# A change to a kernel

A Trainium2 kernel in raw Bass. Each change is traced through the code before it is run; then its result is given, and at the end why.

## The inputs

The reference program's inputs, by name, type and shape:

~~~text
x: float32 [8, 256, 512]
ctx_2048: float32 [8, 256, 512]
g_xattn: float32 [2]
g_ffn: float32 [2]
L0_xattn_w: float32 [512]
L0_xattn_u: float32 [512]
L0_ffn_W1: float32 [2048, 512]
L0_ffn_W2: float32 [512, 2048]
L0_ffn_W3: float32 [2048, 512]
L1_xattn_time_decay: float32 [512]
L1_xattn_time_first: float32 [512]
L1_ffn_gate_w: float32 [8, 512]
L1_ffn_w1: float32 [8, 1024, 512]
L1_ffn_w2: float32 [8, 512, 1024]
L1_ffn_w3: float32 [8, 1024, 512]
~~~

## The kernel

This version passes the check below. Parts that the changes do not touch are left out, as marked.

~~~python
from contextlib import ExitStack
import concourse.bass as bass
from concourse import mybir
F32 = mybir.dt.float32
F16 = mybir.dt.float16
I32 = mybir.dt.int32
ALU = mybir.AluOpType
ACT = mybir.ActivationFunctionType
AX = mybir.AxisListType.X
P = 128
BATCH, T, D = 8, 256, 512
TOK = BATCH * T
NT = 512
NG = TOK // NT
NB = NT // T
C = D // P
W = C * NT
H = 2048
J = H // P
E, I = 8, 1024
IC = I // P
TILES = NT // P
# ... lines 23 to 27 left out
SLOTS = 2 * TOK // P + E - 1
SPARE = (SLOTS - 2 * TOK // P) * P
LIST = E * TOK + SPARE + P
EXPERT = 2 * C * I + IC * D
# ... lines 32 to 38 stand in the diff
    if _g + 1 < NG:
        BRANCHES.append(("pre", _g + 1))
    if _g >= 1:
        BRANCHES.append(("post", _g - 1))
BRANCHES.append(("post", NG - 1))
NORMS = [(k, g, i) for k, g in BRANCHES for i in range(2 if k == "pre" else 1)]
BESIDE = [[("pre", 1, "sums")], [("pre", 1, "norm")], [("pre", 1, "exps"), ("post", -2, "rank")], [("pre", 1, "scan")],
          [("pre", 1, "den")], [("pre", 1, "mix")], [("pre", 1, "sums2")], [("pre", 1, "norm2")],
# ... lines 47 to 54 stand in the diff
    return BRANCHES.index((kind, g))
def norm_index(kind, g, i):
    return NORMS.index((kind, g, i))
# ... lines 58 to 65 stand in the diff
    with ctx:
        def sb(name, shape, dt):
            return ctx.enter_context(nc.sbuf_tensor(name, shape, dt))
        def sem(name):
            return ctx.enter_context(nc.semaphore(name))
        xn_rows = nc.dram_tensor("xn_rows", (TOK + P, D), F32).ap()
        e16 = nc.dram_tensor("e16", (NU * P, 2 * U), F16).ap()
        row_list = nc.dram_tensor("row_list", (LIST, 2), I32).ap()
        weights = sb("weights", [P, 2 * EXPERT], F32)
        w16 = weights[:, :].bitcast(F16)
        n1 = 2 * C * H
        w1s = w16[:, 0:n1].rearrange("p (s c h) -> p s c h", s=2, c=C)
        w3s = w16[:, n1:2 * n1].rearrange("p (s c h) -> p s c h", s=2, c=C)
        w2s = w16[:, 2 * n1:2 * n1 + 2 * J * D].rearrange("p (s j d) -> p s j d", s=2, j=J)
        X = sb("X", [P, 3, C, NT], F32)
        V = sb("V", [P, W], F32)
        K = sb("K", [P, W], F32)
        E1 = sb("E1", [P, W], F32)
        E2 = sb("E2", [P, W], F32)
        SPs = sb("SPs", [P, W], F32)
        SQs = sb("SQs", [P, W], F32)
        xs = sb("xs", [P, 2, 2, C, NT], F16)
# ... lines 88 to 100 left out
        hads = sb("hads", [P, 2, P], F16)
        onesm = sb("onesm", [P, P], F32)
# ... lines 103 to 105 left out
        gw = sb("gw", [P, C, E], F32)
        gsum = sb("gsum", [P, E], F32)
# ... lines 108 to 122 left out
        sl = sb("sl", [P, 4, SLOTS + 1], F32)
        sle = work[:, 0:(SLOTS + 1) * E].rearrange("p (s e) -> p s e", e=E)
        table = sb("table", [P, 4, SLOTS + 1], I32)
        idxt = sb("idxt", [P, 2, 2], I32)
        outl = sb("outl", [P, 2, 2], I32)
        starts = sb("starts", [P, E], I32)
        PS = ctx.enter_context(nc.psum_tensor("PS", [P, 8, NT], F32))
# ... lines 130 to 136 stand in the diff
            lg_done tr_done xt_done raw_done tvar_done tr0_done xn_done x3_out xn_out d_done ex_done
            asg_done rank_done pos_done scat_done cum_done count_done table_done
            idx_in rows_in xT_done xT_used xTl_done up_done act_done slot_down aT_done aT_used aTl_done unit_hi unit_lo
            y_ready gathers g1_done sil_done sig_steps vchain achain gchain""".split()
# ... lines 141 to 147 stand in the diff
        row_s = [sem(f"rows_in{n}") for n in range(2)]
        ysto = [sem(f"y_store{n}") for n in range(2)]
        out_s = [sem(f"out_in{n}") for n in range(2)]
        entry_w = entry[:, :, :, :].bitcast(F32)
        outl_w = outl[:, :, :].bitcast(F32)
        xg = lambda g: X[:, g % 3, :, :].rearrange("p c n -> p (c n)")
        ch = lambda t, c: t[:, c * NT:(c + 1) * NT]
        seq = lambda t: t[:, :].rearrange("p (a t) -> p a t", t=T)
        later = lambda t: seq(t)[:, :, 1:T]
        before = lambda t: seq(t)[:, :, 0:T - 1]
        wide = lambda t: t.rearrange("p (o n) -> p o n", o=1).to_broadcast([P, C, NT])
        cn = lambda t: t.rearrange("p (c n) -> p c n", c=C)
        M_, MSQ, VAR, RS = (E1[:, n * NT:(n + 1) * NT] for n in range(4))
        wstage = work[:, :]
        qstage = [X[:, 1 + n, :, :].rearrange("p c n -> p (c n)") for n in range(2)]
        qtmp = xs[:, 1, :, :, :].rearrange("p a c n -> p (a c n)").bitcast(F32)
        NW, NQ = 2 * C, 4
        def w_dst(u, half):
            return (w1s, w3s)[u // C][:, half, u % C, :]
# ... lines 167 to 169 left out
        CONSTS = [(hads[:, :, :], had), (idn[:, :], ident), (tris[:, :], tri), (ones1[:, :], ones16),
                  (entry[:, :, :, :], tok_id), (ebs[:, :], ebase), (dsc[:, :], desc), (blk[:, :], blocks),
                  (sno[:, :], slot_no), (gw[:, :, :], gate_t)]
        posts_before = lambda b: sum(kind == "post" for kind, _ in BRANCHES[:b])
# ... lines 174 to 181 left out
        def _(sp):
            sp.dma_start(vec[:, :, :], vecs).then_inc(s["hot_in"], 16)
            sp.dma_start(gn[:, :], gains).then_inc(s["hot_in"], 16)
            sp.dma_start(onesm[:, :], ones_mean).then_inc(s["hot_in"], 16)
            sp.dma_start(xg(0), x_cm[0, :, :]).then_inc(x_in[0], 16)
            sp.dma_start(V[:, :], ctx_cm[0, :, :]).then_inc(s["v_in"], 16)
            def load_w(u):
                if u >= 1:
                    sp.wait_ge(s["w_lo"], u)
                sp.dma_start(wstage, (w1t, w3t)[u // C][:, u % C, :]).then_inc(s["w_in"], 16)
            def load_q(u):
                if u >= 2:
                    sp.wait_ge(s["q_lo"], u - 1)
                sp.dma_start(qstage[u % 2], w2t[:, 4 * u:4 * u + 4, :].rearrange("p j d -> p (j d)")).then_inc(q_in[u % 2], 16)
# ... lines 196 to 198 left out
            for t, a in CONSTS:
                sp.dma_start(t, a).then_inc(s["const_in"], 16)
            for item in [x for x in PROLOGUE if isinstance(x, tuple)]:
                if item[0] == "w" and item[1] + 1 < NW:
                    load_w(item[1] + 1)
                if item[0] == "q" and item[1] + 2 < NQ:
                    load_q(item[1] + 2)
            sp.dma_start(row_list.rearrange("(p n) o -> p (n o)", p=P), spare_rows).then_inc(s["spare_in"], 16)
            sp.dma_start(xn_rows[TOK:TOK + P, :], zero_rows).then_inc(s["spare_in"], 16)
            sp.dma_start(out[TOK:TOK + P, :], zero_rows).then_inc(s["spare_in"], 16)
            def load_unit(u, par):
                sp.dma_start(raw[:, par, :], ew[bass.ds(u * P, P), :]).then_inc(unit_in[par], 16)
            def store_unit(u, par):
                sp.wait_ge(s["unit_lo"], u + 1)
                sp.dma_start(e16[bass.ds(u * P, P), :], halves[:, par, :, :].rearrange("p s n -> p (s n)")).then_inc(unit_out[par], 16)
            sp.wait_ge(s["w_lo"], NW)
            load_unit(0, 0)
            load_unit(1, 1)
            with sp.Fori(0, NU // 2 - 1, 1) as m:
                for par in range(2):
                    store_unit(2 * m + par, par)
                    load_unit(2 * m + 2 + par, par)
            for par in range(2):
                store_unit(NU - 2 + par, par)
# ... lines 223 to 239 stand in the diff
            def link(ins):
                chain[0] += 1
                ins.then_inc(s["gchain"], 1)
                gp.wait_ge(s["gchain"], chain[0])
            def butterflies(u):
                a = qstage[u % 2]
                gp.wait_ge(q_in[u % 2], 16 * (u // 2 + 1))
                b4 = qtmp.rearrange("p (b a d) -> p b a d", b=2, a=2)
                a4 = a.rearrange("p (b a d) -> p b a d", b=2, a=2)
                link(gp.tensor_tensor(b4[:, :, 0, :], a4[:, :, 0, :], a4[:, :, 1, :], ADD))
                link(gp.tensor_tensor(b4[:, :, 1, :], a4[:, :, 0, :], a4[:, :, 1, :], SUB))
                link(gp.tensor_tensor(a[:, 0:2 * D], qtmp[:, 0:2 * D], qtmp[:, 2 * D:4 * D], ADD))
                gp.tensor_tensor(a[:, 2 * D:4 * D], qtmp[:, 0:2 * D], qtmp[:, 2 * D:4 * D], SUB).then_inc(s["q_bf"], 1)
                gp.wait_ge(s["q_bf"], u + 1)
            def xsum(kind, g, second):
                b, n = branch_index(kind, g), norm_index(kind, g, int(second))
                if b + second:
# ... lines 257 to 270 stand in the diff
                gp.wait_ge(s["e2_done"], b + 1)
                gp.tensor_tensor(K[:, :], E1[:, :], V[:, :], MUL).then_inc(s["ev1_done"], 1)
                gp.wait_ge(s["q_done"], b + 1)
                gp.wait_ge(s["ev1_done"], b + 1)
                gp.tensor_tensor(E1[:, :], E2[:, :], V[:, :], MUL).then_inc(s["ev2_done"], 1)
            def scatter(g):
                gp.wait_ge(s["spare_in"], 48)
                gp.wait_ge(s["pos_done"], g + 1)
                gp.wait_ge(s["const_in"], 16 * len(CONSTS))
                for i in range(g * TILES, (g + 1) * TILES):
                    for k in range(2):
                        gp.indirect_dma_start(row_list, bass.IndirectOffsetOnAxis(ap=pos[:, k, i:i + 1], axis=0),
                                              entry[:, k, i, :], None).then_inc(s["scat_done"], 16)
# ... lines 284 to 300 stand in the diff
                        run(*step)
            for step in EPILOGUE:
                run(*step)
            gp.wait_ge(s["table_done"], 1)
            gp.wait_ge(s["scat_done"], 16 * 2 * TOK // P)
            gp.wait_ge(s["xn_out"], 16 * NG)
            gp.wait_ge(s["wkv_done"], len(BRANCHES))
            def first_row(i):
                return gp.value_load(table[0:1, 2, bass.ds(i, 1)], min_val=0, max_val=LIST - P)
            def load_list(i, n, par):
                gp.dma_start(idxt[:, par, :], row_list[bass.ds(first_row(i), P), :]).then_inc(idx_s[par], 16)
            def load_out_list(i, par):
                gp.dma_start(outl[:, par, :], row_list[bass.ds(first_row(i), P), :]).then_inc(out_s[par], 16)
            def gather(i, n, par):
                gp.wait_ge(idx_s[par], 16 * n)
                gp.sem_inc(s["gathers"], 1)
                gp.indirect_dma_start(grow[par], None, xn_rows, bass.IndirectOffsetOnAxis(ap=idxt[:, par, 0:1], axis=0)).then_inc(row_s[par], 16)
            def add_out(i, n, par, last=False):
                if not (isinstance(i, int) and i == 0):
# ... lines 320 to 325 left out
                gp.indirect_dma_start(out, bass.IndirectOffsetOnAxis(ap=outl[:, par, 0:1], axis=0), yt[par], None, compute_op=ADD).then_inc(ysto[par], 16)
            gp.wait_ge(s["x3_out"], 16 * NG)
# ... lines 328 to 351 left out
        def _(act):
            chain = [0]
            def link(ins):
                chain[0] += 1
                ins.then_inc(s["achain"], 1)
                act.wait_ge(s["achain"], chain[0])
# ... lines 358 to 368 left out
            def unit_high(u):
                act.wait_ge(unit_in[u % 2], 16 * (u // 2 + 1))
                if u >= 2:
                    act.wait_ge(unit_out[u % 2], 16 * (u // 2))
                act.activation(halves[:, u % 2, 0, :], raw[:, u % 2, :], ACT.Copy, scale=SW).then_inc(s["unit_hi"], 1)
            def w_high(u):
                act.wait_ge(s["w_in"], 16 * (u + 1))
                act.activation(w_dst(u, 0), wstage, ACT.Copy, scale=SW).then_inc(s["w_hi"], 1)
            def q_high(u):
                act.wait_ge(s["q_bf"], u + 1)
                act.activation(q_dst(u, 0), qstage[u % 2], ACT.Copy, scale=SW).then_inc(s["q_hi"], 1)
            def had_high(jj):
                act.wait_ge(s["had_out"], jj + 1)
                for a in range(4):
                    ins = act.activation(w2s[:, 0, 4 * a + jj, :], bank(OUT0 + a), ACT.Copy, scale=float(H) ** -0.5)
                ins.then_inc(s["had_hi"], 1)
            def run(kind, g, step):
                b = branch_index(kind, g)
                layer = 0 if kind == "pre" else 1
                second = step.endswith("2")
                if step in ("sums", "sums2", "norm", "norm2"):
                    n = norm_index(kind, g, int(second))
                if step in ("sums", "sums2"):
                    if second:
                        act.wait_ge(s["wkv_done"], b + 1)
                    else:
                        if b >= 1:
                            act.wait_ge(s["wkv_done"], b)
                        if kind == "pre":
                            act.wait_ge(x_in[g % 3], 16 * (g // 3 + 1))
                        else:
                            act.wait_ge(s["resid_done"], g + 1)
                    act.activation(SPs[:, :], xg(g), ACT.Square).then_inc(s["sq_done"], 1)
                    if second:
                        load_v(b + 1)
                elif step in ("norm", "norm2"):
                    if posts_before(b):
                        act.wait_ge(s["x3_out"], 16 * posts_before(b))
                    act.wait_ge(s["stat_done"], n + 1)
                    act.activation(M_, bank(S0), ACT.Copy)
                    act.activation(MSQ, bank(S0), ACT.Square).then_inc(s["msq_done"], 1)
                    act.wait_ge(s["var_done"], n + 1)
                    link(act.activation(RS, VAR, ACT.Ln, bias=eps[:, 0:1]))
                    act.activation(RS, RS, ACT.Exp, scale=-0.5).then_inc(s["r0_done"], 1)
                elif step == "low":
                    act.wait_ge(s["k_done"], norm_index(kind, g, 1) + 1)
                    if g >= 2:
                        act.wait_ge(s["b_done"], J * (g - 1))
                    act.activation(xs[:, g % 2, 0, :, :].rearrange("p c n -> p (c n)"), K[:, :], ACT.Copy).then_inc(s["xh_done"], 1)
                elif step == "exps":
                    n = norm_index(kind, g, 0)
                    act.wait_ge(s["k_done"], n + 1)
# ... lines 421 to 426 left out
                elif step == "den":
                    act.wait_ge(s["den_done"], b + 1)
                    act.wait_ge(s["ev2_done"], b + 1)
                    link(act.activation(later(E2), later(K), ACT.Ln))
                    act.activation(later(E2), later(E2), ACT.Exp, scale=-1.0).then_inc(s["rec_done"], 1)
                elif step == "rows":
                    load_v(b + 1)
                    for i in range(TILES):
                        act.wait_ge(s["tr_done"], TILES * g + i + 1)
                        act.activation(E1[:, i * D:(i + 1) * D], bank(S0 + i % 2), ACT.Copy).then_inc(s["xt_done"], 1)
                    if g + 3 < NG:
                        act.dma_start(xg(g + 3), x_cm[g + 3, :, :]).then_inc(x_in[g % 3], 16)
                    act.wait_ge(s["xt_done"], TILES * (g + 1))
                    act.dma_start(out[g * NT:(g + 1) * NT, :].rearrange("(i p) d -> p i d", p=P), cn(E1[:, :])).then_inc(s["x3_out"], 16)
                elif step == "gate":
# ... lines 442 to 448 left out
                    act.dma_start(xn_rows[g * NT:(g + 1) * NT, :].rearrange("(i p) d -> p i d", p=P), cn(K[:, :])).then_inc(s["xn_out"], 16)
            def chunk(g, j):
                n = J * g + j
                units = slot_units(g, j)
                unit_high(units[0])
# ... lines 454 to 456 left out
                link(act.activation(sg[:, j % 2, :], bank(ABANK), ACT.Exp, scale=-1.0 / (SW * SX)))
                link(act.activation(sg[:, j % 2, :], sg[:, j % 2, :], ACT.Ln, bias=one[:, 0:1]))
                act.activation(sg[:, j % 2, :], sg[:, j % 2, :], ACT.Exp, scale=-1.0).then_inc(s["sig_done"], 1)
                unit_high(units[1])
                if n >= 2:
# ... lines 462 to 478 stand in the diff
                    for step in steps_beside(g, j):
                        run(*step)
            for step in EPILOGUE:
                run(*step)
            h1 = PS[:, 0:2, :].rearrange("p b n -> p (b n)")
            def block(i, par):
# ... lines 485 to 494 left out
                if not (isinstance(i, int) and i == 0):
                    act.wait_ge(s["slot_down"], i)
                act.activation(aTt[par][:, 0, :, :], aTp, ACT.Copy).then_inc(s["aT_used"], 1)
            act.wait_ge(s["xn_out"], 16 * NG)
# ... lines 499 to 505 left out
        def _(ve):
            chain = [0]
            def link(ins):
                chain[0] += 1
                ins.then_inc(s["vchain"], 1)
                ve.wait_ge(s["vchain"], chain[0])
# ... lines 512 to 515 left out
            for lay in range(2):
                link(ve.tensor_scalar(nm[:, lay, :], vec[:, 1 + 2 * lay, :], 0.0, -1.0, MAXO, MUL))
                link(ve.tensor_tensor(um[:, lay, :], vec[:, 1 + 2 * lay, :], nm[:, lay, :], ADD))
# ... lines 519 to 523 left out
            def newton(r, tmp, var, scale):
                link(ve.tensor_tensor(tmp, r, r, MUL))
                link(ve.scalar_tensor_tensor(tmp, var, EPS, tmp, ADD, MUL))
                link(ve.tensor_scalar(tmp, tmp, -0.5 * scale, 1.5 * scale, MUL, ADD))
                link(ve.tensor_tensor(tmp, tmp, r, MUL))
            def run(kind, g, step):
                b = branch_index(kind, g)
                layer = 0 if kind == "pre" else 1
# ... lines 532 to 558 stand in the diff
                            c = a // NB
                            t = slice(a * T, (a + 1) * T)
                            ins = ve.tensor_tensor_scan(dst[:, t], dec[:, layer, c:c + 1].to_broadcast([P, T]), src[:, t], 0.0, MUL, ADD)
                        last(ins)
# ... lines 563 to 580 stand in the diff
                    ve.scalar_tensor_tensor(xg(g), E1[:, :], sc[:, layer:layer + 1], xg(g), MUL, ADD).then_inc(s["wkv_done"], 1)
                    ve.wait_ge(s["wkv_done"], b + 1)
                elif step == "rows":
                    ve.wait_ge(s["lg_done"], g + 1)
                    ve.tensor_copy(q[0][:, :, :], bank(S1)[:, 0:TILES * E].rearrange("p (i e) -> p i e", e=E)).then_inc(s["raw_done"], 1)
                    for i in range(TILES):
                        ve.wait_ge(s["xt_done"], TILES * g + i + 1)
                        link(ve.bn_stats(st[:, i, :], E1[:, i * D:(i + 1) * D]))
# ... lines 589 to 591 left out
                elif step == "gate":
                    ve.wait_ge(s["tr0_done"], g + 1)
                    newton(rt[:, 0, :], rt[:, 1, :], mv[:, :, 1], 1.0)
                    for i in range(TILES):
                        ins = ve.tensor_scalar(K[:, i * D:(i + 1) * D], E1[:, i * D:(i + 1) * D], mv[:, i, 0:1], rt[:, 1, i:i + 1], SUB, MUL)
                    ins.then_inc(s["xn_done"], 1)
                    wide_e = lambda t: t.rearrange("p (i o) -> p i o", o=1).to_broadcast([P, TILES, E])
                    wide_i = lambda t: t.rearrange("p (o e) -> p o e", o=1).to_broadcast([P, TILES, E])
# ... lines 600 to 610 left out
                    ve.wait_ge(s["const_in"], 16 * len(CONSTS))
# ... lines 612 to 621 left out
                    ve.tensor_tensor(f, oh1, oh2, ADD).then_inc(s["d_done"], 1)
# ... lines 623 to 628 left out
                    for k, (d, keep) in enumerate(((d1, keep1), (d2, keep2))):
                        tt(d, d, keep, MUL)
                        link(ve.tensor_reduce(sm, d, AX, ADD))
                        link(ve.reciprocal(sm, sm))
                        link(ve.tensor_scalar(entry_w[:, k, g * TILES:(g + 1) * TILES, 1], sm, sc[:, 3:4], None, MUL))
                elif step == "rank":
                    ve.wait_ge(s["rank_done"], g + 1)
                    rk = bank(S0)[:, 0:TILES * E].rearrange("p (i e) -> p i e", e=E)
                    wide_i = lambda t: t.rearrange("p (o e) -> p o e", o=1).to_broadcast([P, TILES, E])
                    _, oh1, oh2, _, _, _, _, _, f, tmp = (t[:, :, :] for t in q)
                    link(ve.tensor_tensor(f, rk, wide_i(ebs[:, :]), ADD))
                    for k, oh in enumerate((oh1, oh2)):
                        link(ve.tensor_tensor(tmp, oh, f, MUL))
                        link(ve.tensor_reduce(r4[3][:, :], tmp, AX, ADD))
                        ins = ve.tensor_copy(pos[:, k, g * TILES:(g + 1) * TILES], r4[3][:, :])
                        if k == 0:
# ... lines 645 to 650 stand in the diff
            def chunk(g, j):
                n = J * g + j
                units = slot_units(g, j)
                unit_low(units[0])
                ve.wait_ge(s["sig_done"], n + 1)
                ve.tensor_tensor(sg[:, j % 2, :], bank(ABANK), sg[:, j % 2, :], MUL).then_inc(s["s_done"], 1)
                ve.wait_ge(s["b_done"], n + 1)
                ve.wait_ge(s["s_done"], n + 1)
                ve.scalar_tensor_tensor(sg[:, j % 2, :], sg[:, j % 2, :], SH / (SW * SX) ** 2, bank(BBANK), MUL, MUL).then_inc(s["hid_done"], 1)
# ... lines 660 to 666 stand in the diff
                    ins = ve.scalar_tensor_tensor(X[:, g % 3, c, :], bank(OUT0 + c), sc[:, 2:3], X[:, g % 3, c, :], MUL, ADD)
# ... lines 668 to 692 stand in the diff
                for j in range(J):
                    chunk(g, j)
                    for step in steps_beside(g, j):
                        run(*step)
            resid(NG - 1)
            for step in EPILOGUE:
                run(*step)
            ve.tensor_copy(a16[:, 0, 0, :], cum[:, :]).then_inc(s["cum_done"], 1)
            ve.wait_ge(s["count_done"], 1)
            link(ve.tensor_copy(cnt[:, 0, :], bank(S1)[:, 0:E]))
            wide16 = cnt[:, 0, :].rearrange("p (e o) -> p e o", o=1).to_broadcast([P, E, 16])
            link(ve.tensor_tensor(cmp16[:, :, :], wide16, blk[:, :].rearrange("p (o j) -> p o j", o=1).to_broadcast([P, E, 16]), ALU.is_gt))
            link(ve.tensor_reduce(cnt[:, 1, :], cmp16[:, :, :], AX, ADD))
            link(ve.memset(cnt[:, 3, :], 1.0))
            link(ve.tensor_tensor_scan(cnt[:, 2, :], cnt[:, 3, :], cnt[:, 1, :], 0.0, MUL, ADD))
            link(ve.tensor_scalar(cnt[:, 4, :], cnt[:, 2, :], 1.0, None, ADD))
            link(ve.tensor_copy(starts[:, :], cnt[:, 4, :]))
            sno3 = sno[:, :].rearrange("p (s o) -> p s o", o=1).to_broadcast([P, SLOTS + 1, E])
            cum3 = cnt[:, 2, :].rearrange("p (o e) -> p o e", o=1).to_broadcast([P, SLOTS + 1, E])
            link(ve.tensor_tensor(sle[:, :, :], sno3, cum3, ALU.is_ge))
            link(ve.tensor_reduce(sl[:, 0, :], sle[:, :, :], AX, ADD))
            link(ve.tensor_tensor(sle[:, :, :], sle[:, :, :], cum3, MUL))
            link(ve.tensor_reduce(sl[:, 1, :], sle[:, :, :], AX, MAXO))
            link(ve.tensor_tensor(sl[:, 2, :], sno[:, :], sl[:, 1, :], SUB))
            link(ve.tensor_scalar(sl[:, 2, :], sl[:, 2, :], float(P), None, MUL))
            link(ve.scalar_tensor_tensor(sl[:, 2, :], sl[:, 0, :], float(TOK), sl[:, 2, :], MUL, ADD))
# ... lines 719 to 725 stand in the diff
                link(ve.scalar_tensor_tensor(sl[:, 1, :], sl[:, 0, :], float(e), sl[:, 1, :], ALU.is_equal, ADD))
            link(ve.tensor_scalar(sl[:, 1, :], sl[:, 1, :], float(2 * EXPERT), None, MUL))
            ve.tensor_copy(table[:, 1, :], sl[:, 1, :]).then_inc(s["table_done"], 1)
            h1 = PS[:, 0:2, :].rearrange("p b n -> p (b n)")
            h3 = PS[:, 2:4, :].rearrange("p b n -> p (b n)")
            def hidden(i):
# ... lines 732 to 734 left out
                if not (isinstance(i, int) and i == 0):
                    ve.wait_ge(s["aT_done"], i)
                ve.scalar_tensor_tensor(sil[1], sil[0], SH / (SW * SX) ** 2, h3, MUL, MUL).then_inc(s["act_done"], 1)
            def rows_low(i, par):
                ve.wait_ge(s["xT_used"], i + 1)
                ve.scalar_tensor_tensor(xTt[par][:, 1, :, :], xTp, SX, xTt[par][:, 0, :, :], MUL, SUB).then_inc(s["xTl_done"], 1)
            def hidden_low(i, par):
                ve.wait_ge(s["aT_used"], i + 1)
                ve.tensor_tensor(aTt[par][:, 1, :, :], aTp, aTt[par][:, 0, :, :], SUB).then_inc(s["aTl_done"], 1)
            def evac_y(i, n, par):
                ve.wait_ge(s["slot_down"], i + 2)
                ve.wait_ge(out_s[par], 16 * n)
                ve.tensor_scalar(yt[par], bank(7), outl_w[:, par, 1:2], None, MUL).then_inc(s["y_ready"], 1)
# ... lines 748 to 758 left out
            with ve.Fori(1, (SLOTS - 1) // 2, 1) as m:
# ... lines 760 to 769 left out
        def _(te):
            PAIRS = ((0, 0), (0, 1), (1, 0))
            def run(kind, g, step):
                b = branch_index(kind, g)
                second = step.endswith("2")
# ... lines 775 to 781 stand in the diff
                    te.matmul(bank(S0), onesm[:, :], E2[:, 2 * NT:3 * NT], start=True, stop=True)
                    te.matmul(bank(S1), onesm[:, :], E2[:, 3 * NT:4 * NT], start=True, stop=True).then_inc(s["stat_done"], 1)
                elif step == "rows":
                    te.wait_ge(s["wkv_done"], b + 1)
                    te.wait_ge(s["gw_ready"], 1)
                    xv = X[:, g % 3, :, :]
                    for i in range(TILES):
                        for c in range(C):
                            ins = te.matmul(bank(S1)[:, i * E:(i + 1) * E], xv[:, c, i * P:(i + 1) * P], gw[:, c, :], start=(c == 0), stop=(c == C - 1))
                    ins.then_inc(s["lg_done"], 1)
                    for i in range(TILES):
                        if i == 1:
                            te.wait_ge(s["raw_done"], g + 1)
                        if i >= 2:
                            te.wait_ge(s["xt_done"], TILES * g + i - 1)
                        for c in range(C):
                            ins = te.transpose(bank(S0 + i % 2)[:, c * P:(c + 1) * P], xv[:, c, i * P:(i + 1) * P], idn[:, :])
                        ins.then_inc(s["tr_done"], 1)
                elif step == "rank":
                    te.wait_ge(s["asg_done"], g + 1)
                    te.wait_ge(s["var_done"], norms_taken[0])
                    te.wait_ge(s["xt_done"], TILES * (g + 1))
                    for i in range(TILES):
                        o = bank(S0)[:, i * E:(i + 1) * E]
                        te.matmul(o, tris[:, :], a16[:, 0, i, :], start=True, stop=False)
                        ins = te.matmul(o, ones1[:, :], a16[:, 1, i, :], start=False, stop=True)
                    ins.then_inc(s["rank_done"], 1)
            norms_taken = [0]
            def up(g, j):
                for bk, w, sem_, free in ((ABANK, w1s, "a_done", "s_done"), (BBANK, w3s, "b_done", "hid_done")):
                    if not (isinstance(j, int) and J * g + j == 0):
                        te.wait_ge(s[free], J * g + j)
                    for n, (a, b) in enumerate(PAIRS):
                        for c in range(C):
                            ins = te.matmul(bank(bk), w[:, a, c, bass.ds(j * P, P)], xs[:, g % 2, b, c, :],
                                            start=(n == 0 and c == 0), stop=(n == 2 and c == C - 1))
                    ins.then_inc(s[sem_], 1)
            def down(g, j, par):
                te.wait_ge(s["hl_done"], J * g + j + 1)
                first, last = isinstance(j, int) and j == 0, isinstance(j, int) and j == J - 1
                if first and g >= 1:
                    te.wait_ge(s["resid_done"], g)
                for c in range(C):
                    for n, (a, b) in enumerate(PAIRS):
                        ins = te.matmul(bank(OUT0 + c), w2s[:, a, j, c * P:(c + 1) * P], hs[:, par, b, :],
                                        start=first and n == 0, stop=last and n == 2)
# ... lines 828 to 848 stand in the diff
            for g in range(NG):
                te.wait_ge(s["xs_ready"], g + 1)
                up(g, 0)
                for j in range(1, J):
                    up(g, j)
                    down(g, j - 1, (j - 1) % 2)
                    for step in steps_beside(g, j - 1):
                        run(*step)
                down(g, J - 1, (J - 1) % 2)
                for step in steps_beside(g, J - 1):
                    run(*step)
            for step in EPILOGUE:
                run(*step)
            te.wait_ge(s["cum_done"], 1)
            te.matmul(bank(S1)[:, 0:E], ones1[:, :], a16[:, 0, 0, :], start=True, stop=True).then_inc(s["count_done"], 1)
            te.wait_ge(s["table_done"], 1)
            load = lambda row, i, top: te.value_load(table[0:1, row, bass.ds(i, 1)], min_val=0, max_val=top)
            def rows_t(i, n, par):
                te.wait_ge(row_s[par], 16 * n)
                if not (isinstance(i, int) and i == 0):
                    te.wait_ge(s["xTl_done"], i)
                for c in range(C):
                    ins = te.transpose(bank(4)[:, c * P:(c + 1) * P], grow[par][:, c * P:(c + 1) * P], idn[:, :])
                    if isinstance(i, int) and i == 0 and c == 0:
                        ins.then_inc(s["slot_down"], 1)
                ins.then_inc(s["xT_done"], 1)
            ROWS_FIRST = ((0, 0), (0, 1), (1, 0))
# ... lines 876 to 883 stand in the diff
                    for k, (b, a) in enumerate(ROWS_FIRST):
                        for n in range(2 * I // NT):
                            ins = te.matmul(bank(n), xTt[par][:, b, c, :], weights_of(off, 2 * I // NT * c + n, a),
                                            start=(c == 0 and k == 0), stop=(c == C - 1 and k == 2))
                ins.then_inc(s["up_done"], 1)
            def experts_down(i, par):
                off = load(1, i, 2 * EXPERT)
                te.wait_ge(s["aTl_done"], i + 1)
                te.wait_ge(s["y_ready"], i + 1)
                for c in range(IC):
                    for k, (b, a) in enumerate(ROWS_FIRST):
                        ins = te.matmul(bank(7), aTt[par][:, b, c, :], weights_of(off, 2 * C * I // U + c, a),
                                        start=(c == 0 and k == 0), stop=(c == IC - 1 and k == 2))
                ins.then_inc(s["slot_down"], 1)
            def hidden_t(i):
                te.wait_ge(s["act_done"], i + 2)
                if not (isinstance(i, int) and i == 0):
# ... lines 901 to 916 left out
def kernel(**inputs):
# ... lines 918 to 931 left out
    wide = lambda v, dt: np.broadcast_to(np.asarray(v, dt), (P, len(v)))
# ... lines 933 to 967 left out
~~~

## The check

Each version is built for the chip and then run in the instruction-level simulator with its race detector on. The run must end, and the outputs must be finite and agree with the reference within bounds. A version can fail by a data race, a semaphore race, a deadlock, NaN or inf, wrong values, a read of memory that it has not written, or a refusal by the build. The simulator fills memory that was never written with NaN and refuses most reads of bytes that still belong to an earlier tile.

## Change 1, to the kernel above

~~~diff
--- before.py
+++ after.py
@@ -32,7 +32,8 @@
 U = NT
 EU = EXPERT // U
 NU = E * EU
-SLOT_UNITS = NU // (NG * J)
+CHUNK_UNITS = [4, 3, 2, 3, 3, 2, 4, 3, 4, 3, 2, 3, 3, 2, 4, 3]
+assert NG * sum(CHUNK_UNITS) == NU
 ADD, SUB, MUL, MAXO = ALU.add, ALU.subtract, ALU.mult, ALU.max
 BRANCHES = [("pre", 0)]
 for _g in range(NG):
@@ -47,8 +48,9 @@
           [("pre", 1, "low"), ("post", -1, "sums")], [("post", -1, "norm")], [("post", -1, "exps")],
           [("post", -1, "scan")], [("post", -1, "den")], [("post", -1, "mix")], [("post", -1, "rows")],
           [("post", -1, "gate")]]
-PROLOGUE = ["sums", ("w", 0), "norm", ("q", 0), ("w", 1), "exps", ("q", 1), ("w", 2), "scan", ("w", 3), ("q", 2), "den",
-            ("w", 4), "mix", ("q", 3), ("w", 5), "sums2", ("w", 6), "norm2", ("w", 7), "low"]
+PROLOGUE = ["sums", ("q", 0), "norm", ("q", 1), ("w", 0), "router", "exps", ("q", 2), ("w", 1), "scan", ("w", 2), ("q", 3),
+            "den", ("w", 3), "mix", ("w", 4), ("w", 5), ("h", 0), "next groups", "sums2", ("h", 1), ("w", 6), "norm2",
+            ("h", 2), ("w", 7), "low", ("h", 3)]
 EPILOGUE = [("post", NG - 1, s) for s in ("sums", "norm", "exps")] + [("post", NG - 2, "rank")] + \
            [("post", NG - 1, s) for s in ("scan", "den", "mix", "rows", "gate", "rank")]
 def branch_index(kind, g):
@@ -58,8 +60,8 @@
 def steps_beside(g, j):
     return [(kind, g + d, step) for kind, d, step in BESIDE[j] if 0 <= g + d < NG]
 def slot_units(g, j):
-    n = SLOT_UNITS * (J * g + j)
-    return range(n, n + SLOT_UNITS)
+    n = g * sum(CHUNK_UNITS) + sum(CHUNK_UNITS[:j])
+    return range(n, n + CHUNK_UNITS[j])
 def build(nc, x_cm, ctx_cm, vecs, gains, w1t, w3t, w2t, gate_t, ew, had, ones_mean, ident,
           tri, ones16, tok_id, ebase, desc, blocks, slot_no, spare_rows, zero_rows, out):
     ctx = ExitStack()
@@ -130,7 +132,7 @@
         bank = lambda n: PS[:, n, :]
         ABANK, BBANK, OUT0, S0, S1 = 0, 1, 2, 6, 7
         names = """const_in hot_in gains_th scal_ready decay_a dec_ready gsum_ready gmean_ready gw_ready zeroed
-            w_in w_hi w_lo q_bf q_hi q_lo xsum_done had_out had_hi had_lo spare_in
+            w_in w_hi w_lo q_bf q_hi q_lo kc_done p_done num_done had_out had_hi had_lo spare_in
             v_in v_used sq_done sums_done stat_done msq_done var_done r0_done k_done xh_done xs_ready
             e1_done e2_done ev1_done ev2_done q_done den_done rec_done wkv_done
             a_done b_done sig_done s_done hid_done hh_done hl_done down_done out_done resid_done
@@ -141,7 +143,7 @@
         s = {n: sem(n) for n in names}
         x_in = [sem(f"x_in{n}") for n in range(3)]
         q_in = [sem(f"q_in{n}") for n in range(2)]
-        wl = sem("expert_in")
+        wl = [sem(f"expert_in{n}") for n in range(2)]
         unit_in = [sem(f"unit_in{n}") for n in range(2)]
         unit_out = [sem(f"unit_out{n}") for n in range(2)]
         idx_s = [sem(f"idx_in{n}") for n in range(2)]
@@ -223,17 +225,27 @@
             for par in range(2):
                 sp.wait_ge(unit_out[par], 16 * (NU // 2))
             sp.wait_ge(s["down_done"], NG * J)
-            wreg = w16.rearrange("p (b c n) -> p b c n", b=2, c=EU)
-            e16v = e16.rearrange("(e c p) n -> e p c n", e=E, c=EU)
+            pieces = EU // 2
+            wreg = w16.rearrange("p (b c n) -> p b c n", b=2, c=pieces)
+            e16v = e16.rearrange("(e c u p) n -> e c p u n", e=E, c=pieces, u=2)
+            def load_piece(e, c, par):
+                sp.dma_start(wreg[:, e % 2, bass.ds(c, 1), :].rearrange("p o (u n) -> p (o u) n", u=2),
+                             e16v[e, bass.ds(c, 1), :, :, :].rearrange("o p u n -> p (o u) n")).then_inc(wl[par], 16)
             for e in range(E):
-                if e >= 1:
-                    sp.wait_ge(wl, 16 * e)
                 if e == 2:
                     sp.wait_ge(s["table_done"], 1)
                 if e >= 2:
                     first = sp.value_load(starts[0:1, e - 2:e - 1], min_val=1, max_val=SLOTS + 1)
                     sp.wait_ge(s["slot_down"], first)
-                sp.dma_start(wreg[:, e % 2, :, :], e16v[e, :, :, :]).then_inc(wl, 16)
+                before = 16 * (pieces // 2) * e
+                for par in range(2):
+                    if e >= 1:
+                        sp.wait_ge(wl[par], before)
+                    load_piece(e, par, par)
+                with sp.Fori(1, pieces // 2, 1) as m:
+                    for par in range(2):
+                        sp.wait_ge(wl[par], before + 16 * m)
+                        load_piece(e, 2 * m + par, par)
         @blockv.gpsimd
         def _(gp):
             chain = [0]
@@ -257,14 +269,32 @@
                     gp.wait_ge(s["wkv_done"], b + second)
                 if n >= 1:
                     gp.wait_ge(s["stat_done"], n)
-                    gp.wait_ge(s["xsum_done"], n)
+                    gp.wait_ge(s["sums_done"], n)
                 if kind == "pre" and not second:
                     gp.wait_ge(x_in[g % 3], 16 * (g // 3 + 1))
                 if kind == "post":
                     gp.wait_ge(s["resid_done"], g + 1)
                 xv = xg(g)
                 link(gp.tensor_tensor(E2[:, 0:2 * NT], xv[:, 0:2 * NT], xv[:, 2 * NT:4 * NT], ADD))
-                gp.tensor_tensor(E2[:, 2 * NT:3 * NT], E2[:, 0:NT], E2[:, NT:2 * NT], ADD).then_inc(s["xsum_done"], 1)
+                link(gp.tensor_tensor(E2[:, 2 * NT:3 * NT], E2[:, 0:NT], E2[:, NT:2 * NT], ADD))
+                gp.wait_ge(s["sq_done"], n + 1)
+                link(gp.tensor_tensor(SPs[:, 0:2 * NT], SPs[:, 0:2 * NT], SPs[:, 2 * NT:4 * NT], ADD))
+                gp.tensor_tensor(E2[:, 3 * NT:4 * NT], SPs[:, 0:NT], SPs[:, NT:2 * NT], ADD).then_inc(s["sums_done"], 1)
+            def centre(kind, g, second):
+                b, n = branch_index(kind, g), norm_index(kind, g, int(second))
+                gp.wait_ge(s["msq_done"], n + 1)
+                if posts_before(b):
+                    gp.wait_ge(s["xn_out"], 16 * posts_before(b))
+                gp.tensor_tensor(cn(K[:, :]), cn(xg(g)), wide(M_), SUB).then_inc(s["kc_done"], 1)
+            def numerator(b):
+                gp.wait_ge(s["p_done"], b + 1)
+                gp.wait_ge(s["ev2_done"], b + 1)
+                gp.tensor_tensor(later(E1), later(E1), before(SPs), ADD).then_inc(s["num_done"], 1)
+            def low(g):
+                gp.wait_ge(s["xh_done"], g + 1)
+                gp.wait_ge(s["k_done"], norm_index("pre", g, 1) + 1)
+                f = lambda half: xs[:, g % 2, half, :, :].rearrange("p c n -> p (c n)")
+                gp.tensor_tensor(f(1), K[:, :], f(0), SUB).then_inc(s["xs_ready"], 1)
             def products(b):
                 gp.wait_ge(s["v_in"], 16 * (b + 1))
                 gp.wait_ge(s["e1_done"], b + 1)
@@ -284,17 +314,21 @@
             def run(kind, g, step):
                 if step in ("sums", "sums2"):
                     xsum(kind, g, step == "sums2")
+                if step in ("norm", "norm2"):
+                    centre(kind, g, step == "norm2")
+                if step == "low":
+                    low(g)
                 if step == "exps":
                     products(branch_index(kind, g))
+                if step == "scan":
+                    numerator(branch_index(kind, g))
                 if step == "rank":
                     scatter(g)
-            run("pre", 0, "sums")
-            butterflies(0)
-            butterflies(1)
-            run("pre", 0, "exps")
-            butterflies(2)
-            butterflies(3)
-            run("pre", 0, "sums2")
+            for item in PROLOGUE:
+                if isinstance(item, str):
+                    run("pre", 0, item)
+                elif item[0] == "q":
+                    butterflies(item[1])
             for g in range(NG):
                 for j in range(J):
                     for step in steps_beside(g, j):
@@ -462,17 +496,17 @@
                     act.wait_ge(s["down_done"], n - 1)
                 act.wait_ge(s["hid_done"], n + 1)
                 act.activation(hs[:, j % 2, 0, :], sg[:, j % 2, :], ACT.Copy).then_inc(s["hh_done"], 1)
-                unit_high(units[2])
+                for u in units[2:]:
+                    unit_high(u)
             for item in PROLOGUE:
-                if isinstance(item, str):
+                if item == "next groups":
+                    act.wait_ge(s["q_lo"], NQ)
+                    for g in (1, 2):
+                        act.dma_start(xg(g), x_cm[g, :, :]).then_inc(x_in[g], 16)
+                elif isinstance(item, str):
                     run("pre", 0, item)
                 else:
-                    (w_high if item[0] == "w" else q_high)(item[1])
-            act.wait_ge(s["q_lo"], NQ)
-            for g in (1, 2):
-                act.dma_start(xg(g), x_cm[g, :, :]).then_inc(x_in[g], 16)
-            for jj in range(4):
-                had_high(jj)
+                    {"w": w_high, "q": q_high, "h": had_high}[item[0]](item[1])
             for g in range(NG):
                 for j in range(J):
                     chunk(g, j)
@@ -532,27 +566,14 @@
                 second = step.endswith("2")
                 if step in ("sums", "sums2", "norm", "norm2"):
                     n = norm_index(kind, g, int(second))
-                if step in ("sums", "sums2"):
-                    ve.wait_ge(s["sq_done"], n + 1)
-                    link(ve.tensor_tensor(SPs[:, 0:2 * NT], SPs[:, 0:2 * NT], SPs[:, 2 * NT:4 * NT], ADD))
-                    ve.tensor_tensor(E2[:, 3 * NT:4 * NT], SPs[:, 0:NT], SPs[:, NT:2 * NT], ADD).then_inc(s["sums_done"], 1)
-                elif step in ("norm", "norm2"):
+                if step in ("norm", "norm2"):
                     ve.wait_ge(s["msq_done"], n + 1)
                     ve.tensor_tensor(VAR, bank(S1), MSQ, SUB).then_inc(s["var_done"], 1)
-                    if posts_before(b):
-                        ve.wait_ge(s["xn_out"], 16 * posts_before(b))
-                    link(ve.tensor_tensor(cn(K[:, :]), cn(xg(g)), wide(M_), SUB))
-                    if kind == "pre" and not second:
-                        ve.wait_ge(x_in[g % 3], 16 * (g // 3 + 1))
                     ve.wait_ge(s["r0_done"], n + 1)
                     ve.wait_ge(s["var_done"], n + 1)
                     newton(RS, MSQ, VAR, SX if second else 1.0)
+                    ve.wait_ge(s["kc_done"], n + 1)
                     ve.tensor_tensor(cn(K[:, :]), cn(K[:, :]), wide(MSQ), MUL).then_inc(s["k_done"], 1)
-                elif step == "low":
-                    ve.wait_ge(s["xh_done"], g + 1)
-                    ve.wait_ge(s["k_done"], norm_index(kind, g, 1) + 1)
-                    f = lambda half: xs[:, g % 2, half, :, :].rearrange("p c n -> p (c n)")
-                    ve.tensor_tensor(f(1), K[:, :], f(0), SUB).then_inc(s["xs_ready"], 1)
                 elif step == "scan":
                     def scan(dst, src, last):
                         for a in range(C * NB):
@@ -563,18 +584,18 @@
                     ve.wait_ge(s["e1_done"], b + 1)
                     scan(SQs, E1, lambda ins: ins.then_inc(s["q_done"], 1))
                     ve.wait_ge(s["ev1_done"], b + 1)
-                    scan(SPs, K, link)
+                    scan(SPs, K, lambda ins: ins.then_inc(s["p_done"], 1))
                 elif step == "den":
                     ve.wait_ge(s["e2_done"], b + 1)
                     ve.wait_ge(s["q_done"], b + 1)
+                    ve.wait_ge(s["p_done"], b + 1)
                     ve.tensor_tensor(later(K), later(E2), before(SQs), ADD).then_inc(s["den_done"], 1)
-                    ve.wait_ge(s["ev2_done"], b + 1)
-                    link(ve.tensor_tensor(later(E1), later(E1), before(SPs), ADD))
                 elif step == "mix":
                     ve.wait_ge(s["rec_done"], b + 1)
                     ve.wait_ge(s["den_done"], b + 1)
                     link(ve.tensor_tensor(later(K), later(K), later(E2), MUL))
                     link(ve.scalar_tensor_tensor(later(K), later(K), -2.0, later(E2), ADD, MUL))
+                    ve.wait_ge(s["num_done"], b + 1)
                     link(ve.tensor_tensor(later(E1), later(E1), later(K), MUL))
                     ve.tensor_scalar(seq(E1)[:, :, 0:1], seq(V)[:, :, 0:1], -1.0, None, MUL).then_inc(s["v_used"], 1)
                     ve.wait_ge(s["v_used"], b + 1)
@@ -645,6 +666,18 @@
                             link(ins)
                     ins.then_inc(s["pos_done"], 1)
                     ve.wait_ge(s["pos_done"], g + 1)
+            def router():
+                ve.wait_ge(s["const_in"], 16 * len(CONSTS))
+                ve.tensor_reduce(gsum[:, :], gw[:, :, :].rearrange("p c e -> p e c"), AX, ADD).then_inc(s["gsum_ready"], 1)
+                ve.wait_ge(s["gmean_ready"], 1)
+                ve.wait_ge(s["gsum_ready"], 1)
+                link(ve.tensor_copy(gsum[:, :], bank(S0)[:, 0:E]))
+                ve.tensor_tensor(gw[:, :, :], gw[:, :, :], gsum[:, :].rearrange("p (o e) -> p o e", o=1).to_broadcast([P, C, E]), SUB).then_inc(s["gw_ready"], 1)
+            def had_low(jj):
+                ve.wait_ge(s["had_hi"], jj + 1)
+                for a in range(4):
+                    ins = ve.scalar_tensor_tensor(w2s[:, 1, 4 * a + jj, :], bank(OUT0 + a), float(H) ** -0.5, w2s[:, 0, 4 * a + jj, :], MUL, SUB)
+                ins.then_inc(s["had_lo"], 1)
             def unit_low(u):
                 ve.wait_ge(s["unit_hi"], u + 1)
                 ve.scalar_tensor_tensor(halves[:, u % 2, 1, :], raw[:, u % 2, :], SW, halves[:, u % 2, 0, :], MUL, SUB).then_inc(s["unit_lo"], 1)
@@ -660,7 +693,8 @@
                 unit_low(units[1])
                 ve.wait_ge(s["hh_done"], n + 1)
                 ve.tensor_tensor(hs[:, j % 2, 1, :], sg[:, j % 2, :], hs[:, j % 2, 0, :], SUB).then_inc(s["hl_done"], 1)
-                unit_low(units[2])
+                for u in units[2:]:
+                    unit_low(u)
             def resid(g):
                 ve.wait_ge(s["down_done"], J * (g + 1))
                 for c in range(C):
@@ -668,25 +702,18 @@
                 ins.then_inc(s["resid_done"], 1)
                 ve.wait_ge(s["resid_done"], g + 1)
             for item in PROLOGUE:
-                if isinstance(item, str):
+                if item == "router":
+                    router()
+                elif isinstance(item, str):
                     run("pre", 0, item)
+                elif item[0] == "h":
+                    had_low(item[1])
                 elif item[0] == "w":
                     ve.wait_ge(s["w_hi"], item[1] + 1)
                     ve.scalar_tensor_tensor(w_dst(item[1], 1), wstage, SW, w_dst(item[1], 0), MUL, SUB).then_inc(s["w_lo"], 1)
                 else:
                     ve.wait_ge(s["q_hi"], item[1] + 1)
                     ve.scalar_tensor_tensor(q_dst(item[1], 1), qstage[item[1] % 2], SW, q_dst(item[1], 0), MUL, SUB).then_inc(s["q_lo"], 1)
-            ve.wait_ge(s["const_in"], 16 * len(CONSTS))
-            ve.tensor_reduce(gsum[:, :], gw[:, :, :].rearrange("p c e -> p e c"), AX, ADD).then_inc(s["gsum_ready"], 1)
-            ve.wait_ge(s["gmean_ready"], 1)
-            ve.wait_ge(s["gsum_ready"], 1)
-            link(ve.tensor_copy(gsum[:, :], bank(S0)[:, 0:E]))
-            ve.tensor_tensor(gw[:, :, :], gw[:, :, :], gsum[:, :].rearrange("p (o e) -> p o e", o=1).to_broadcast([P, C, E]), SUB).then_inc(s["gw_ready"], 1)
-            for jj in range(4):
-                ve.wait_ge(s["had_hi"], jj + 1)
-                for a in range(4):
-                    ins = ve.scalar_tensor_tensor(w2s[:, 1, 4 * a + jj, :], bank(OUT0 + a), float(H) ** -0.5, w2s[:, 0, 4 * a + jj, :], MUL, SUB)
-                ins.then_inc(s["had_lo"], 1)
             for g in range(NG):
                 if g >= 1:
                     resid(g - 1)
@@ -719,7 +746,7 @@
             link(ve.tensor_copy(table[:, 2, :], sl[:, 2, :]))
             link(ve.tensor_scalar(sl[:, 0, :], sl[:, 0, :], float(E - 1), None, ALU.min))
             link(ve.tensor_copy(table[:, 0, :], sl[:, 0, :]))
-            link(ve.tensor_scalar(sl[:, 3, :], sl[:, 0, :], 1.0, 16.0, ADD, MUL))
+            link(ve.tensor_scalar(sl[:, 3, :], sl[:, 0, :], 1.0, 16.0 * (EU // 4), ADD, MUL))
             link(ve.tensor_copy(table[:, 3, :], sl[:, 3, :]))
             link(ve.tensor_scalar(sl[:, 1, :], sl[:, 0, :], 1.0, None, ALU.is_equal))
             for e in range(3, E, 2):
@@ -775,7 +802,6 @@
                 if step in ("sums", "sums2"):
                     n = norm_index(kind, g, int(second))
                     te.wait_ge(s["sums_done"], n + 1)
-                    te.wait_ge(s["xsum_done"], n + 1)
                     if n >= 1:
                         te.wait_ge(s["var_done"], n)
                     norms_taken[0] = n + 1
@@ -828,21 +854,27 @@
                 ins.then_inc(s["down_done"], 1)
                 return ins
             te.wait_ge(s["hot_in"], 48)
-            run("pre", 0, "sums")
-            run("pre", 0, "sums2")
-            te.wait_ge(s["gsum_ready"], 1)
-            te.wait_ge(s["var_done"], 2)
-            te.matmul(bank(S0)[:, 0:E], onesm[:, :], gsum[:, :], start=True, stop=True).then_inc(s["gmean_ready"], 1)
-            te.wait_ge(s["const_in"], 16 * len(CONSTS))
-            te.wait_ge(s["q_lo"], NQ)
-            for jj in range(4):
-                if jj >= 1:
-                    te.wait_ge(s["had_lo"], jj)
-                for a in range(4):
-                    for n, (k, half) in enumerate((k, half) for k in range(4) for half in range(2)):
-                        sign = bin(a & k).count("1") % 2
-                        ins = te.matmul(bank(OUT0 + a), hads[:, sign, :], w2s[:, half, 4 * k + jj, :], start=(n == 0), stop=(n == 7))
-                ins.then_inc(s["had_out"], 1)
+            for item in PROLOGUE:
+                if item == "router":
+                    te.wait_ge(s["gsum_ready"], 1)
+                    te.wait_ge(s["var_done"], 1)
+                    te.matmul(bank(S0)[:, 0:E], onesm[:, :], gsum[:, :], start=True, stop=True).then_inc(s["gmean_ready"], 1)
+                elif isinstance(item, str):
+                    if item == "sums2":
+                        te.wait_ge(s["gw_ready"], 1)
+                    run("pre", 0, item)
+                elif item[0] == "h":
+                    jj = item[1]
+                    if jj == 0:
+                        te.wait_ge(s["const_in"], 16 * len(CONSTS))
+                        te.wait_ge(s["q_lo"], NQ)
+                    else:
+                        te.wait_ge(s["had_lo"], jj)
+                    for a in range(4):
+                        for n, (k, half) in enumerate((k, half) for k in range(4) for half in range(2)):
+                            sign = bin(a & k).count("1") % 2
+                            ins = te.matmul(bank(OUT0 + a), hads[:, sign, :], w2s[:, half, 4 * k + jj, :], start=(n == 0), stop=(n == 7))
+                    ins.then_inc(s["had_out"], 1)
             te.wait_ge(s["had_lo"], 4)
             te.wait_ge(s["w_lo"], NW)
             te.wait_ge(s["gw_ready"], 1)
@@ -876,8 +908,9 @@
             def weights_of(off, unit, half):
                 return w16[:, bass.ds(off + (2 * unit + half) * U, U)]
             def experts_up(i, par):
-                loads, off = load(3, i, 16 * E), load(1, i, 2 * EXPERT)
-                te.wait_ge(wl, loads)
+                loads, off = load(3, i, 16 * (EU // 4) * E), load(1, i, 2 * EXPERT)
+                te.wait_ge(wl[0], loads)
+                te.wait_ge(wl[1], loads)
                 te.wait_ge(s["xTl_done"], i + 1)
                 te.wait_ge(s["act_done"], i + 1)
                 for c in range(C):
~~~

### Trace

1. Hunks in order.
- `CHUNK_UNITS` replaces `SLOT_UNITS`. It sets how many expert units are converted per chunk.
- `PROLOGUE` is reordered and gains `"router"`, `("h", jj)` and `"next groups"`. `slot_units` uses prefix sums.
- Semaphore names: `xsum_done` goes; `kc_done`, `p_done` and `num_done` come. `wl` becomes a pair.
- sync: expert weights load in 12 pieces per expert, alternating over `wl[0]` and `wl[1]`.
- gpsimd: the square sums (SPs, E2), `centre` (K), `numerator` (E1, SPs) and `low` (xs) move here. The prologue loops over `PROLOGUE`.
- scalar: `units[2:]`; the `PROLOGUE` dispatch covers had and the next groups.
- vector: the moved steps go; `scan` of SPs signals `p_done`; `router` and `had_low` become items.
- vector table row 3 is scaled by `16.0 * (EU // 4)`.
- tensor: the prologue loop, router and had (banks 2 to 6), and `experts_up` waiting on both `wl`.

2. Chunk units: 4+3+2+3+3+2+4+3 = 24, twice is 48. EXPERT = 8192+4096 = 12288, EU = 24, NU = 192 = 4·48. The assertion holds. For j=2 there are two units, so `units[2:]` is empty and `units[0]` and `units[1]` exist. The vector and scalar engines consume the same ranges, and chunk j=15 of g=3 ends at unit 191.

3. Expert pieces: `pieces` = 12, so `wreg` has n = 49152/(2·12) = 2048 = two units of 1024. The source `(e c u p) n` gives 8·12·2·128 rows. Per expert each parity gets 6 loads. For e=0, pieces 0 and 1 issue without a wait; m=1 waits for 16 and m=5 waits for 80, then issues pieces 10 and 11, which bring 96. For e=1, `before` = 96 is awaited first. Only one load per semaphore is in flight, so no intermediate count can mislead. The reader waits for (e+1)·16·6 = 96(e+1) on both, which equals the total. This part closes.

4. The square sums on gpsimd: does SPs get overwritten early? The scalar Square for `sums2` waits `wkv_done` ≥ b+1. The vector scan into SPs comes after `msq_done`, which descends from `stat_done` and thus from `sums_done`. The E2 slots are guarded by `stat_done` ≥ n. No unordered pair appears here.

5. `centre` reads M_ after `msq_done`, and `xsum` on the same engine has already waited for `x_in`. The vector engine multiplies K only after `gp.tensor_tensor(cn(K[:, :]), ...).then_inc(s["kc_done"], 1)` has signalled. The removed vector wait on `x_in` is therefore replaced by a chain through `kc_done`. The `xn_out` wait moved along with the write of K. All operands are in SBUF, as a GpSimd instruction needs, since by the Trainium skill's PSUM page GpSimd cannot reach PSUM.

6. `numerator` waits `p_done` and `ev2_done`. Mix waits `num_done` before it touches E1, and `den` waits `p_done` before it overwrites K. V is released by `v_used`, which is after `num_done`. `low` waits `xh_done` and `k_done`, and the next `centre` follows it on gpsimd behind the `link` waits of the `xsum` between them. Data ordering in these steps holds.

7. Router: tensor waits `var_done` ≥ 1, so both readers of banks 6 and 7 have finished the first statistics. `sums2` on tensor waits `gw_ready`, which follows the copy out of bank 6. The other engines pass `"router"` through `run`, where no printed branch matches.

8. Now the prologue queues, since each engine blocks in its own program order. gpsimd runs: sums, q0, norm, q1, exps, q2, scan, q3, sums2, norm2, low. Scalar runs: sums, q0, norm, q1, w0, exps, q2, w1, w2, q3, den, and so on. Vector runs: q0, norm, q1, w0, router, q2, w1, scan, w2, q3, den, and so on.

9. First items by hand. gpsimd sums waits `sq_done` 1 from scalar sums. q0: `q_bf` = 1, then `q_hi` = 1, then `q_lo` = 1. Norm: `stat_done` 1, `msq_done` 1, `kc_done` 1, `k_done` 1. q1 brings `q_bf`, `q_hi` and `q_lo` to 2. w0 gives `w_lo` = 1. Router completes. Scalar exps waits `k_done` 1, which is present, and produces E1 and E2 with `e1_done` and `e2_done` (lines left out, but the printed waits rely on those names).

10. gpsimd exps calls `products(0)`. It waits `v_in`, `e1_done` and `e2_done`, writes K, and increments `ev1_done`. Then comes `gp.wait_ge(s["q_done"], b + 1)`, which needs `q_done` ≥ 1. Who increments it? Only `scan(SQs, E1, lambda ins: ins.then_inc(s["q_done"], 1))` in the vector step `"scan"`. The wait is needed, because the following instruction overwrites E1, which that scan reads.

11. Can vector reach `"scan"`? The list has `"exps", ("q", 2), ("w", 1), "scan"`. Vector's `("q", 2)` is `ve.wait_ge(s["q_hi"], item[1] + 1)`, needing `q_hi` = 3. `q_hi` comes only from scalar `q_high(2)`, which begins `act.wait_ge(s["q_bf"], u + 1)`, needing `q_bf` = 3. `q_bf` comes only from `butterflies(2)` on gpsimd, which stands after `"exps"` in the same loop, behind the blocked `q_done` wait.

12. Is there an escape? Counts at the block are `q_bf` = 2, `q_hi` = 2 and `q_done` = 0, and no other printed line increments them. The earlier code had butterflies 0 and 1 ahead of exps on gpsimd, while vector took `"scan"` before `("q", 2)`, so `q_done` could arrive. The new list puts q2 between exps and scan for all three engines, and the ring closes: gpsimd on `q_done`, vector on `q_hi`, scalar on `q_bf`. Reordering inside an engine does not help, since these waits sit in each queue in order.

13. Remaining places, briefly. `"next groups"` waits `q_lo` = 4 before X slots 1 and 2 are overwritten, which covers the staging. The had items wait `had_lo` between rounds, protecting banks 2 to 5. Neither is reached. sync blocks soon too, at `load_w(2)`, waiting for `w_lo` = 2.

14. Weighing: the new operands look legal, no earlier race was found, and the three-engine ring holds on every schedule from the first group on. The forecast is a deadlock in the prologue, at gpsimd's `q_done` wait in `products(0)`.

Verdict before the run: it deadlocks (chance of passing: 2 in 100).

### Result

The version deadlocked.

~~~text
DeadlockException: Deadlock detected!
simulate(): machine quiescent with 56 timeline(s) still parked — deadlock:
  core 0 I-1311: parked on SemWait { wait: SyncWait { sync_type: semaphore, id: 113, ant_name: Some("q_bf"), wait_mode: sem_ge_imm, wait_value: Some(3), wait_reg: None }, receive_overhead_ns: 8 }
  core 0 I-2994: parked on SemWait { wait: SyncWait { sync_type: semaphore, id: 114, ant_name: Some("q_hi"), wait_mode: sem_ge_imm, wait_value: Some(3), wait_reg: None }, receive_overhead_ns: 7 }
[cut]
~~~

## Trying a fix

Steps 10 to 12 found this fault: the message's waits for `q_bf` 3 and `q_hi` 3 are scalar's and vector's sides of that ring; the message is cut before gpsimd's `q_done`. A repair must move `("q", 2)` out from between `"exps"` and `"scan"`.

~~~diff
--- before.py
+++ after.py
@@ -49,5 +49,5 @@
           [("post", -1, "scan")], [("post", -1, "den")], [("post", -1, "mix")], [("post", -1, "rows")],
           [("post", -1, "gate")]]
-PROLOGUE = ["sums", ("q", 0), "norm", ("q", 1), ("w", 0), "router", "exps", ("q", 2), ("w", 1), "scan", ("w", 2), ("q", 3),
+PROLOGUE = ["sums", ("q", 0), "norm", ("q", 1), ("w", 0), "router", "exps", ("w", 1), "scan", ("q", 2), ("w", 2), ("q", 3),
             "den", ("w", 3), "mix", ("w", 4), ("w", 5), ("h", 0), "next groups", "sums2", ("h", 1), ("w", 6), "norm2",
             ("h", 2), ("w", 7), "low", ("h", 3)]
~~~

Vector now reaches `scan` after `w_hi` 2, which needs no butterfly, so `q_done` and `p_done` arrive; gpsimd then finishes `products(0)` and `numerator(0)` and runs `butterflies(2)`. The relative order of the loads on sync is unchanged. The later items `den`, `mix`, had and `sums2` close no new ring by the printed waits. The remaining risk is a race in the moved gpsimd steps, or something in the left-out lines, that the deadlock hid; a pass is expected. Chance of passing: 85 in 100.

The patched version passed the check.

The run confirms the patched list order in the simulator; the patched version was not run on a chip. The patch cures the fault, but gives up `butterflies(2)` ahead of `numerator(0)`. "must move" is too strong: by the printed code, deferring gpsimd's `q_done` wait and the product behind it to `"scan"` would also open the ring. "needs no butterfly" is false: sync queues `load_w(1)` behind `load_q(3)`, which waits for `q_lo` 2.

## Why change 1 failed

The rule, from the code: each queue meets its waits in program order, so an item placed ahead of a step in its queue may not wait, directly or through other queues, for work that stands behind a wait for that step. Before the change gpsimd also ran exps ahead of `butterflies(2)`, but vector reached `"scan"` before `("q", 2)`. The waits form a true cycle, so a chip would hang too (not run).

The trace in hindsight. Steps 10 to 12 decided it and hold; step 12's remark on reordering holds for waits left in their printed order.

Step 9 rested on left-out lines for the scalar exps. The scalar queue's parked wait in `q_high(2)`, which follows exps in `PROLOGUE`, fits its claim that scalar passed that step. Step 7's last sentence holds for gpsimd and scalar only: vector calls `router()`, and sync takes only the tuples of the list.

Steps 2 to 7 closed doubts about the new buffers, semaphores and expert pieces. The patched version differs from the failing one only in the list order and passed, so the simulator raised nothing against them; that settles nothing about a chip.

To carry over. When a shared schedule list is reordered and several engines walk it, write each engine's queue out in full and follow every wait to its incrementing item, checking that no item waits, directly or through other queues, for work that stands behind a wait for a later step of the item's own queue.
